# Respread of the output-norm chain and rebuilt tail of the FFN pipeline: last tile's FP4 work and the last two output norms on VectorE, final two stores on their own semaphore

A Trainium2 kernel in raw Bass, reviewed for correctness before it was run.

## The reference

~~~python
import numpy as np
import jax
import jax.numpy as jnp
def _softmax(x, axis=-1):
    return jax.nn.softmax(x, axis=axis)
def _gelu(x):
    return jax.nn.gelu(x, approximate=True)
def _silu(x):
    return jax.nn.silu(x)
def _sigmoid(x):
    return jax.nn.sigmoid(x)
def _layernorm(x, axis=-1, eps=1e-05):
    m = jnp.mean(x, axis=axis, keepdims=True)
    v = jnp.var(x, axis=axis, keepdims=True)
    return (x - m) / jnp.sqrt(v + eps)
def _scatter_add(tgt, idx, src, axis=0):
    return tgt.at[idx].add(src)
def _segment_sum(src, seg, n):
    return jax.ops.segment_sum(src, seg, n)
kernel_name = 'mk_seq_postln_d1_jaxref_r4_a4c088'
def setup_inputs(seed: int=0):
    np.random.seed(seed)
    _w = jnp.asarray
    def _L0_attn_setup():
        import jax, jax.numpy as jnp
        import numpy as np
        B, T, HS = (2, 512, 256)
        QK, VD, NH = (256, 512, 8)
        HD_QK, HD_V = (QK // NH, VD // NH)
        SCALE_BASE = 512.0
        EPS = 1e-05
        def _xpos(q, k, offset=0):
            L, D = (q.shape[1], q.shape[-1])
            half = D // 2
            scale_vec = (jnp.arange(0, D, 2, dtype=jnp.float32) + 0.4 * D) / (1.4 * D)
            pos = jnp.arange(L + offset, dtype=jnp.float32)
            scale = scale_vec[None, :] ** (pos[:, None] / SCALE_BASE)
            inv_freq = 1.0 / 10000.0 ** (jnp.arange(half, dtype=jnp.float32) / half)
            sinus = pos[:, None] * inv_freq[None, :]
            sin, cos = (jnp.sin(sinus), jnp.cos(sinus))
            scale, sin, cos = (scale[-L:], sin[-L:], cos[-L:])
            def dup(m):
                return jnp.repeat(m, 2, axis=-1)
            def rot(x):
                x1, x2 = (x[..., ::2], x[..., 1::2])
                return jnp.stack((-x2, x1), axis=-1).reshape(x.shape)
            def apply(x, s):
                return x * dup(cos * s) + rot(x) * dup(sin * s)
            return (apply(q, scale), apply(k, 1.0 / scale))
        def _reference_tuple_inner(hidden_states, w_qkv, w_gated, w_proj, decay):
            Bsz, L, _ = hidden_states.shape
            qkv = hidden_states @ w_qkv.T
            q, k, v = (qkv[..., :QK], qkv[..., QK:2 * QK], qkv[..., 2 * QK:])
            q, k = _xpos(q, k)
            q = q.reshape(Bsz, L, NH, HD_QK).transpose(0, 2, 1, 3)
            k = k.reshape(Bsz, L, NH, HD_QK).transpose(0, 2, 1, 3)
            v = v.reshape(Bsz, L, NH, HD_V).transpose(0, 2, 1, 3)
            idx = jnp.arange(L)
            expo = idx[:, None] - idx[None, :]
            causal = expo >= 0
            dm = jnp.where(causal[None], decay[:, None, None] ** jnp.where(causal, expo, 0).astype(jnp.float32)[None], 0.0)
            scale = HD_QK ** (-0.5)
            retention = jnp.einsum('bhtd,bhsd->bhts', q, k) * scale * dm[None]
            out = jnp.einsum('bhts,bhsv->bhtv', retention, v)
            curr_kv = jnp.einsum('bhsd,bhsv,hs->bhdv', k, v, dm[:, -1, :])
            x = out.transpose(0, 2, 1, 3).reshape(Bsz, L, NH, HD_V)
            mu = x.mean(-1, keepdims=True)
            var = ((x - mu) ** 2).mean(-1, keepdims=True)
            normed = ((x - mu) / jnp.sqrt(var + EPS)).reshape(Bsz, L, VD)
            gate = jax.nn.silu(hidden_states @ w_gated.T)
            y = gate * normed @ w_proj.T
            return (y, curr_kv)
        key = jax.random.key(seed)
        ks = jax.random.split(key, 4)
        hidden_states = jax.random.normal(ks[0], (B, T, HS), dtype=jnp.float32)
        w_qkv = jax.random.normal(ks[1], (2 * QK + VD, HS), dtype=jnp.float32) * 0.02
        w_gated = jax.random.normal(ks[2], (VD, HS), dtype=jnp.float32) * 0.02
        w_proj = jax.random.normal(ks[3], (HS, VD), dtype=jnp.float32) * 0.02
        decay = jnp.asarray(1.0 - np.exp(np.linspace(np.log(1 / 32), np.log(1 / 128), NH)), dtype=jnp.float32)
        return {'hidden_states': hidden_states, 'w_qkv': w_qkv, 'w_gated': w_gated, 'w_proj': w_proj, 'decay': decay}
    _L0_attn_in = _L0_attn_setup()
    def _L0_ffn_setup():
        import jax, jax.numpy as jnp
        import numpy as np
        BLOCK = 16
        _GRID = jnp.array([0.0, 0.5, 1.0, 1.5, 2.0, 3.0, 4.0, 6.0], dtype=jnp.float32)
        _MID = jnp.array([0.25, 0.75, 1.25, 1.75, 2.5, 3.5, 5.0], dtype=jnp.float32)
        def fp4_quant_dequant(x):
            shape = x.shape
            xb = x.reshape(shape[:-1] + (shape[-1] // BLOCK, BLOCK))
            scale = jnp.max(jnp.abs(xb), axis=-1, keepdims=True) / 6.0
            scale = jnp.maximum(scale, jnp.float32(1e-12))
            xn = xb / scale
            idx = jnp.searchsorted(_MID, jnp.abs(xn))
            q = _GRID[idx] * jnp.sign(xn) * scale
            return q.reshape(shape)
        def fp4_linear(x, w):
            xq = fp4_quant_dequant(x)
            wq = fp4_quant_dequant(w)
            return jnp.einsum('bsk,nk->bsn', xq, wq)
        key = jax.random.key(seed)
        k1, k2, k3, k4 = jax.random.split(key, 4)
        H, I = (256, 704)
        x = jax.random.normal(k1, (4, 1024, H), dtype=jnp.float32)
        w_gate = jax.random.normal(k2, (I, H), dtype=jnp.float32) * 0.02
        w_up = jax.random.normal(k3, (I, H), dtype=jnp.float32) * 0.02
        w_down = jax.random.normal(k4, (H, I), dtype=jnp.float32) * 0.02
        return {'x': x, 'w_gate': w_gate, 'w_up': w_up, 'w_down': w_down}
    _L0_ffn_in = _L0_ffn_setup()
    _d = {'L0_attn_hidden_states': _L0_attn_in['hidden_states'], 'L0_attn_w_qkv': _L0_attn_in['w_qkv'], 'L0_attn_w_gated': _L0_attn_in['w_gated'], 'L0_attn_w_proj': _L0_attn_in['w_proj'], 'L0_attn_decay': _L0_attn_in['decay'], 'L0_ffn_w_gate': _L0_ffn_in['w_gate'], 'L0_ffn_w_up': _L0_ffn_in['w_up'], 'L0_ffn_w_down': _L0_ffn_in['w_down']}
    _x0 = _d['L0_attn_hidden_states']
    _d['L0_attn_hidden_states'] = jax.random.normal(jax.random.fold_in(jax.random.key(seed), 1), (2, 2048, 256), dtype=_x0.dtype)
    del _x0
    return _d
def reference(L0_attn_hidden_states, L0_attn_w_qkv, L0_attn_w_gated, L0_attn_w_proj, L0_attn_decay, L0_ffn_w_gate, L0_ffn_w_up, L0_ffn_w_down):
    def _L0_attn_ref(hidden_states, w_qkv, w_gated, w_proj, decay):
        import jax, jax.numpy as jnp
        import numpy as np
        B, T, HS = (2, 512, 256)
        QK, VD, NH = (256, 512, 8)
        HD_QK, HD_V = (QK // NH, VD // NH)
        SCALE_BASE = 512.0
        EPS = 1e-05
        def _xpos(q, k, offset=0):
            L, D = (q.shape[1], q.shape[-1])
            half = D // 2
            scale_vec = (jnp.arange(0, D, 2, dtype=jnp.float32) + 0.4 * D) / (1.4 * D)
            pos = jnp.arange(L + offset, dtype=jnp.float32)
            scale = scale_vec[None, :] ** (pos[:, None] / SCALE_BASE)
            inv_freq = 1.0 / 10000.0 ** (jnp.arange(half, dtype=jnp.float32) / half)
            sinus = pos[:, None] * inv_freq[None, :]
            sin, cos = (jnp.sin(sinus), jnp.cos(sinus))
            scale, sin, cos = (scale[-L:], sin[-L:], cos[-L:])
            def dup(m):
                return jnp.repeat(m, 2, axis=-1)
            def rot(x):
                x1, x2 = (x[..., ::2], x[..., 1::2])
                return jnp.stack((-x2, x1), axis=-1).reshape(x.shape)
            def apply(x, s):
                return x * dup(cos * s) + rot(x) * dup(sin * s)
            return (apply(q, scale), apply(k, 1.0 / scale))
        def _reference_tuple_inner(hidden_states, w_qkv, w_gated, w_proj, decay):
            Bsz, L, _ = hidden_states.shape
            qkv = hidden_states @ w_qkv.T
            q, k, v = (qkv[..., :QK], qkv[..., QK:2 * QK], qkv[..., 2 * QK:])
            q, k = _xpos(q, k)
            q = q.reshape(Bsz, L, NH, HD_QK).transpose(0, 2, 1, 3)
            k = k.reshape(Bsz, L, NH, HD_QK).transpose(0, 2, 1, 3)
            v = v.reshape(Bsz, L, NH, HD_V).transpose(0, 2, 1, 3)
            idx = jnp.arange(L)
            expo = idx[:, None] - idx[None, :]
            causal = expo >= 0
            dm = jnp.where(causal[None], decay[:, None, None] ** jnp.where(causal, expo, 0).astype(jnp.float32)[None], 0.0)
            scale = HD_QK ** (-0.5)
            retention = jnp.einsum('bhtd,bhsd->bhts', q, k) * scale * dm[None]
            out = jnp.einsum('bhts,bhsv->bhtv', retention, v)
            curr_kv = jnp.einsum('bhsd,bhsv,hs->bhdv', k, v, dm[:, -1, :])
            x = out.transpose(0, 2, 1, 3).reshape(Bsz, L, NH, HD_V)
            mu = x.mean(-1, keepdims=True)
            var = ((x - mu) ** 2).mean(-1, keepdims=True)
            normed = ((x - mu) / jnp.sqrt(var + EPS)).reshape(Bsz, L, VD)
            gate = jax.nn.silu(hidden_states @ w_gated.T)
            y = gate * normed @ w_proj.T
            return (y, curr_kv)
        return _reference_tuple_inner(hidden_states, w_qkv, w_gated, w_proj, decay)[0]
    def _L0_ffn_ref(x, w_gate, w_up, w_down):
        import jax, jax.numpy as jnp
        import numpy as np
        BLOCK = 16
        _GRID = jnp.array([0.0, 0.5, 1.0, 1.5, 2.0, 3.0, 4.0, 6.0], dtype=jnp.float32)
        _MID = jnp.array([0.25, 0.75, 1.25, 1.75, 2.5, 3.5, 5.0], dtype=jnp.float32)
        def fp4_quant_dequant(x):
            shape = x.shape
            xb = x.reshape(shape[:-1] + (shape[-1] // BLOCK, BLOCK))
            scale = jnp.max(jnp.abs(xb), axis=-1, keepdims=True) / 6.0
            scale = jnp.maximum(scale, jnp.float32(1e-12))
            xn = xb / scale
            idx = jnp.searchsorted(_MID, jnp.abs(xn))
            q = _GRID[idx] * jnp.sign(xn) * scale
            return q.reshape(shape)
        def fp4_linear(x, w):
            xq = fp4_quant_dequant(x)
            wq = fp4_quant_dequant(w)
            return jnp.einsum('bsk,nk->bsn', xq, wq)
        gate = fp4_linear(x, w_gate)
        y = fp4_linear(x, w_up)
        h = jax.nn.silu(gate) * y
        return fp4_linear(h, w_down)
    x = L0_attn_hidden_states
    x = _layernorm(x + _L0_attn_ref(x, L0_attn_w_qkv, L0_attn_w_gated, L0_attn_w_proj, L0_attn_decay), axis=-1)
    x = _layernorm(x + _L0_ffn_ref(x, L0_ffn_w_gate, L0_ffn_w_up, L0_ffn_w_down), axis=-1)
    return x
_drawn_inputs = setup_inputs
def setup_inputs(seed=0):
    import zlib
    import numpy as np
    out = dict(_drawn_inputs(seed))
    spreads = {}
    factors = {}
    for name, (base, spread) in spreads.items():
        noise = np.random.default_rng([zlib.crc32(name.encode()), seed]).standard_normal(out[name].shape)
        drawn = base * np.exp(spread * noise) if base else spread * noise
        out[name] = jnp.asarray(drawn.astype(out[name].dtype))
    for name, factor in factors.items():
        out[name] = (out[name] * factor).astype(out[name].dtype)
    return out
~~~

## The kernel before

This version passed the check below.

Parts that the change does not touch are left out, as marked.

~~~python
from contextlib import ExitStack
import numpy as np
import concourse.bass as bass
from concourse import mybir
from concourse.alu_op_type import AluOpType as ALU
F32 = mybir.dt.float32
BF16 = mybir.dt.bfloat16
F32R = mybir.dt.float32r
U32 = mybir.dt.uint32
I32 = mybir.dt.int32
ACT = mybir.ActivationFunctionType
AX = mybir.AxisListType
P = 128
BATCH, SEQ, DM = 2, 2048, 256
QK, VD, HEADS = 256, 512, 8
DQ, DV = QK // HEADS, VD // HEADS
FF = 704
BLOCK = 16
KC = DM // P
CHUNKS = SEQ // P
TILES = BATCH * CHUNKS
PAIRS = QK // 2
GROUPS = 2
PER = HEADS // GROUPS
WIN = 2 * QK + 2 * VD
BANK = 512
GU = 2 * FF
GU_TILES = GU // P
VC = VD // P
FC = -(-FF // P)
F_AT = [min(P * c, FF - P) for c in range(FC)]
F_OLD = FC * P - FF
EPS = 1e-5
FP4_MAX, SCALE_MIN = 6.0, 1e-12
TIE_DOWN = 1.0 + 2.0 ** -22
EXPONENT = 0x7F800000
ROUNDER_BY, ROUNDER_FROM = 0.75 * 2.0 ** 22, 1.125 * 2.0 ** 22
FP4_STEPS = 6
SIZE_BY, SIZE_FROM = 2.0 ** 22, 1.5 * 2.0 ** 22
H_STEPS = 4
ROOT_A = (8.0 / 3.0) ** 0.2
ROOT_GUESS = 0x5F1FFFF9
ROOT_K = 0.703952253 / ROOT_A
ROOT_C = 0.703952253 * 2.38924456 / ROOT_A
ROOT_1 = -(10.0 / 3.0) / ROOT_A ** 2
ROOT_2 = 5.0 / ROOT_A ** 4
POW_STEPS = 2 + P.bit_length() - 1
POW_PITCH = 264
LOOP_FROM, LOOP_TO = 4, TILES // 2 - 1
PIECES = LOOP_TO - LOOP_FROM
W4 = GU_TILES * DM + KC * FF
PIECE = W4 // PIECES
assert PIECE * PIECES == W4 and PIECE % BLOCK == 0
NORMS = HEADS + 1
ZEROED = 4
WARM = 5
LAG = 3
NORM_STEPS = 8
QUAD = 4
QUAD_STEPS = 12
def slot(h):
    return 2 * (h % PER) + h // PER
def retention_ffn(nc, x_tok, x_feat, w_in, w_proj, w_gu, w_down, decay, tables, eye, pow_dram, out):
    with ExitStack() as ctx:
        def sb(name, shape, dt=F32):
            return ctx.enter_context(nc.sbuf_tensor(name, shape, dt))
        def psum(name, shape):
            return ctx.enter_context(nc.psum_tensor(name, shape, F32))
        def sem(name):
            return ctx.enter_context(nc.semaphore(name))
# ... lines 71 to 161 left out
        v_mean_ready, v_centred = sem("v_mean_ready"), sem("v_centred")
        cos_done, sin_done, rot_ready = sem("cos_done"), sem("sin_done"), sem("rot_ready")
        turned, qkT_ready, rowtile_done = sem("turned"), sem("qkT_ready"), sem("rowtile_done")
        scores_done, ret_ready = sem("scores_done"), sem("ret_ready")
        qd_ready, kd_ready = sem("qd_ready"), sem("kd_ready")
        out_done, upd_done = sem("out_done"), sem("upd_done")
        state_summed, state_placed = sem("state_summed"), sem("state_placed")
        squared, opened_ready, heads_summed, resid_stats_done, resid_summed = (
            sem(s) for s in ("squared", "opened_ready", "heads_summed", "resid_stats_done", "resid_summed"))
        joint_step = sem("joint_step")
        rstd_ready, joint_ready, gated_ready = sem("rstd_ready"), sem("joint_ready"), sem("gated_ready")
        gated_turned, gatedT_ready, gatedT_lo_ready, y_done = (sem(s) for s in ("gated_turned", "gatedT_ready", "gatedT_lo_ready", "y_done"))
        wproj_hi_ready, wproj_lo_ready = sem("wproj_hi_ready"), sem("wproj_lo_ready")
        resid_done, x1_ready = sem("resid_done"), sem("x1_ready")
        w_turned, w_hi_ready, w_lo_ready = sem("w_turned"), sem("w_hi_ready"), sem("w_lo_ready")
        xT_done, xq_hi_ready, xq_lo_ready = sem("xT_done"), sem("xq_hi_ready"), sem("xq_lo_ready")
        gu_done = [sem(f"gu{j}_done") for j in range(3)]
        silu_done = [sem("silu0_done"), sem("silu1_done")]
        h_done = sem("h_done")
        hT_done, hT_hi_ready, hT_lo_ready, z_done = sem("hT_done"), sem("hT_hi_ready"), sem("hT_lo_ready"), sem("z_done")
        resid2_done, stats2_done, quad_step = sem("resid2_done"), sem("stats2_done"), sem("quad_step")
        quad_ready, out_ready, xq_ready = sem("quad_ready"), sem("out_ready"), sem("xq_ready")
        pow_rows = bass.AP(tensor=pow_dram.tensor, offset=0, ap=[[POW_PITCH, HEADS + 1], [1, POW_PITCH]])
        flip = wgu_lo[:, 0, 0:(HEADS + 1) * P].bitcast(F32).rearrange("p (h t) -> p h t", t=P)
        xt_dram = x_tok.rearrange("b (c p) k -> c b p k", p=P)
        xf_dram = x_feat.rearrange("b (k p) (c t) -> c b p k t", p=P, t=P)
        tab_dram = tables.rearrange("(c p) f w j -> c p f w j", p=P)
        out_dram = out.rearrange("b (c p) k -> c b p k", p=P)
        w4_gu = w4[:, 0:GU_TILES * DM].rearrange("p (r k) -> p r k", k=DM)
        w4_down = w4[:, GU_TILES * DM:W4].rearrange("p (r k) -> p r k", k=FF)
        raw, wproj = views(x1[:].rearrange("p t k -> p (t k)"), (KC, WIN), (VC, DM))
        GU_COLS = [(BANK * j, min(BANK, GU - BANK * j)) for j in range(3)]
        G1 = FF - BANK
        U1 = BANK - G1
        GU_GROUPS = [(c, r, min(4, GU_TILES - r)) for c in range(KC) for r in range(0, GU_TILES, 4)]
        W_GROUPS = len(GU_GROUPS) + FC // 2
        W_PARTS = [range(0, 3), range(3, 5), range(5, W_GROUPS)]
        flat = lambda t: t.rearrange("p g t -> p (g t)")
        turned_h, fresh_up = flat(score)[:, 0:FC * P], flat(proj[:, 1:3])[:, G1:G1 + FF]
        head_cols = lambda t: t.rearrange("p (h v) -> p h v", v=DV)
        x1_flat, steps_flat, scales_flat = (t[:].rearrange("p t k -> p (t k)") for t in (x1, x_steps, x_scales))
        over_blocks = lambda t: t.rearrange("p (b e) -> p b e", e=BLOCK)
        spread = lambda t: t.unsqueeze(2).to_broadcast([P, t.shape[1], BLOCK])
# ... lines 205 to 244 left out
        def _(sp):
            def load_xf(c, b):
                n = 2 * c + b
                need(sp, x_hi_ready, n - 1)
                need(sp, x_lo_ready, n - 1)
                sp.dma_start(xf[:, b], xf_dram[c, b]).then_inc(ld_xf[b], 16)
            def load_xt(c, b):
                need(sp, resid_done, 2 * c + b - 1)
                sp.dma_start(xt[:, b], xt_dram[c, b]).then_inc(ld_xt[b], 16)
            def load_tab(c):
                need(sp, cos_done, 2 * c)
                need(sp, sin_done, 2 * c)
                sp.dma_start(tab[:], tab_dram[c]).then_inc(ld_tab, 16)
            sp.dma_start(dcol[:], decay.rearrange("(h a) -> h a", a=1)).then_inc(ld_decay, 16)
            load_xf(0, 0)
            load_xf(0, 1)
            load_tab(0)
            sp.dma_start(ident[:], eye).then_inc(ld_const, 16)
            sp.wait_ge(pow_step, POW_STEPS)
            sp.dma_start(pow_rows, powers[:]).then_inc(pow_saved, 16)
            sp.wait_ge(pow_saved, 16)
            sp.dma_start(flip, bass.AP(tensor=pow_dram.tensor, offset=1, ap=[[1, P], [POW_PITCH, HEADS + 1], [1, P]])).then_inc(ld_flip, 16)
            for j in range(PER):
                src = bass.AP(tensor=pow_dram.tensor, offset=j * POW_PITCH + P + 1,
                             ap=[[0, DQ], [PER * POW_PITCH, GROUPS], [1, P]])
                sp.dma_start(dq[DQ * j:DQ * (j + 1)], src).then_inc(ld_dq, 16)
            load_xf(1, 0)
            load_xf(1, 1)
            sp.dma_start(wproj[:], w_proj.rearrange("(c p) n -> p c n", p=P)).then_inc(ld_proj, 16)
            sp.dma_start(w4_gu, w_gu.rearrange("(r p) k -> p r k", p=P)).then_inc(ld_w4, 16)
            sp.dma_start(w4_down, w_down.rearrange("(r p) k -> p r k", p=P)).then_inc(ld_w4, 16)
            load_tab(1)
            def load_chunk(c):
                load_xf(c + 1, 0)
                load_xf(c + 1, 1)
                load_tab(c + 1)
                for b in range(2):
                    load_xt(c - 1, b)
            load_chunk(1)
            with sp.Fori(2, CHUNKS - 1) as c:
                load_chunk(c)
            for c in (CHUNKS - 2, CHUNKS - 1):
                for b in range(2):
                    load_xt(c, b)
            def store(c, b):
                sp.wait_ge(out_ready, 2 * c + b + 1)
                sp.dma_start(out_dram[c, b], x1[:, 2 * c + b]).then_inc(stored[b], 16)
            with sp.Fori(0, CHUNKS) as c:
                for b in range(2):
                    store(c, b)
            for b in range(2):
                sp.wait_ge(stored[b], 16 * CHUNKS)
        @block.scalar
        def _(act):
            for j in (1, 0, 2):
                cols = slice(BANK * j, BANK * (j + 1))
                act.dma_start(raw[:, :, cols], w_in.rearrange("(c p) n -> p c n", p=P)[:, :, cols]).then_inc(ld_win[j], 16)
            def split_x(n, b):
                act.wait_ge(ld_xf[b], loads(n, b))
                need(act, g_done, n - 1)
                act.activation(x_hi[:, b], xf[:, b], ACT.Copy).then_inc(x_hi_ready, 1)
            def copy_gatedT(n):
                act.wait_ge(gated_turned, n + 1)
                need(act, y_done, n)
                act.activation(gatedT_hi[:], turn[:], ACT.Copy).then_inc(gatedT_ready, 1)
            def round_x_from(n):
                act.wait_ge(x_fp4["step"], FP4_STEPS // 2 * (n - 2))
                part = x_fp4["rounder"][:, 0, 0:width(n)]
                act.activation(part, part, ACT.Copy, bias=ROUNDER_FROM, scale=ROUNDER_BY).then_inc(x_fp4["rounder_ready"], 2)
            def round_w_from(piece):
                act.wait_ge(w_fp4["step"], FP4_STEPS * (piece + 1))
                part = w_fp4["rounder"][:, 0]
                act.activation(part, part, ACT.Copy, bias=ROUNDER_FROM, scale=ROUNDER_BY).then_inc(w_fp4["rounder_ready"], 1)
            def size_h(n, b):
                act.wait_ge(h_fp4["step"], H_STEPS * (n + 1))
                act.activation(h_size[:, b], h_unit[:, b], ACT.Abs, scale=SIZE_BY).then_inc(h_fp4["rounder_ready"], 1)
            def copy_qkT(n):
                act.wait_ge(turned, n + 1)
# ... lines 323 to 333 left out
            def square_heads(n):
                act.wait_ge(out_done, n + 1)
                need(act, heads_summed, n)
                act.activation(squares[:], mixed[:], ACT.Square, scale=DV ** -0.5).then_inc(squared, 1)
            def normalise_heads(n, b):
                act.wait_ge(rstd_ready, n + 2 - b)
# ... lines 340 to 345 left out
            def norm_x1(n):
                act.wait_ge(joint_ready, n)
                for row, t in enumerate((n - 5, n - 4)):
                    if valid(t):
                        act.activation(x1[:, t], resid[:, 1 - row], ACT.Identity, bias=shift[:, row], scale=rstd[:, row, 0:1]).then_inc(x1_ready, 1)
            def place_state(n, b):
                act.wait_ge(state_summed, n + 1)
# ... lines 353 to 399 left out
            def turn_weights(group):
# ... lines 401 to 409 left out
                if old < BANK:
                    act.activation(wdown_hi[F_OLD:P, c + 1], src[F_OLD:P, old:BANK], ACT.Copy).then_inc(w_hi_ready, 1)
            def split_xq(n, b):
                act.wait_ge(xT_done, n + 1)
                need(act, gu_done[2], n - 1)
                need(act, xq_lo_ready, n)
                act.activation(xq_hi[:, b].rearrange("p c t -> p (c t)"), turn[:, 0:DM], ACT.Copy).then_inc(xq_hi_ready, 1)
            def open_ffn(n, part):
# ... lines 418 to 420 left out
                act.activation(silu[:, cols[0]:cols[1]], proj[:, part, 0:cols[1] - cols[0]], ACT.Silu).then_inc(silu_done[part], 1)
            def split_h(n, b):
                act.wait_ge(hT_done, n + 1)
                need(act, z_done, n - 1)
                act.activation(hT_hi[:, b], turned_h, ACT.Copy).then_inc(hT_hi_ready, 1)
            def norm_out(n, slot, ready):
                act.wait_ge(quad_ready, ready)
                act.activation(x1[:, n], x1[:, n], ACT.Identity, bias=quad["shift"][:, slot:slot + 1], scale=quad["rstd"][:, slot:slot + 1]).then_inc(out_ready, 1)
            def ffn_body(n, k):
                b = k % 2
                if valid(n):
                    open_ffn(n, 0)
                if valid(n + 1):
                    split_xq(n + 1, 1 - b)
                if valid(n - 3):
                    split_h(n - 3, 1 - b)
                if valid(n):
                    open_ffn(n, 1)
                if valid(n - 1):
                    size_h(n - 1, 1 - b)
                if k == 3 and valid(n - 11) and valid(n):
                    for slot in (0, 1):
                        norm_out(n - 11 + slot, slot, n - 7)
                if k == 0 and valid(n - 12) and valid(n - 1):
                    for slot in (2, 3):
                        norm_out(n - 12 + slot, slot, n - 8)
                if isinstance(n, int) and n == TILES + 1:
                    for slot in range(QUAD):
                        norm_out(TILES - 2 * QUAD + slot, slot, TILES - QUAD)
                elif isinstance(n, int) and n == TILES + 2:
                    for slot in (0, 1):
                        norm_out(TILES - QUAD + slot, slot, TILES - 2)
                elif isinstance(n, int) and n >= TILES + 3:
                    norm_out(n - 5, (n - 5) % QUAD, n - 4)
            def finish(n):
                if n < LAG:
                    copy_gatedT(TILES - LAG + n)
                if n < 2:
                    normalise_heads(TILES - 2 + n, n)
                if n == 0:
                    norm_x1(TILES)
                elif n == 2:
                    round_x_from(TILES)
                elif n == 4:
                    norm_x1(TILES + 2)
                elif n == 6:
                    round_x_from(TILES + 2)
                    norm_x1(TILES + 4)
                    round_x_from(TILES + 4)
            both_loops(act, body, ffn_body, finish)
        @block.vector
        def _(dve):
            dve.memset(state_bd[:], 0.0).then_inc(zeroed, 1)
            dve.memset(powers[:], 0.0).then_inc(zeroed, 1)
            dve.memset(state[:], 0.0).then_inc(zeroed, 1)
            dve.memset(moments[:], 1.0).then_inc(zeroed, 1)
            dve.memset(w_fp4["scale"][:], 0.0).then_inc(w_fp4["ready"], 1)
            dve.wait_ge(zeroed, ZEROED)
            dve.memset(powers[:, P:P + 1], 1.0).then_inc(pow_step, 1)
# ... lines 480 to 495 left out
            def rotate_sum(n, b):
# ... lines 497 to 503 left out
                dve.tensor_tensor(half[:, :, :, 0], part(qk_cos, 0), part(qk_sin, 1), ALU.subtract)
                dve.tensor_tensor(half[:, :, :, 1], part(qk_cos, 1), part(qk_sin, 0), ALU.add).then_inc(rot_ready, 1)
            def decay_q(n):
                dve.wait_ge(qkT_ready, n + 1)
# ... lines 508 to 519 left out
            def add_resid(n, b):
                dve.wait_ge(y_done, n + 1)
                dve.wait_ge(ld_xt[b], loads(n, b))
                need(dve, x1_ready, n - 1)
                dve.tensor_tensor(resid[:, b], y, xt[:, b], ALU.add).then_inc(resid_done, 1)
            def resid_stats(n, b):
                dve.wait_ge(resid_done, n + 1)
# ... lines 527 to 532 left out
            def sum_squares(n, b):
                need(dve, resid_stats_done, n - LAG + 1)
                need(dve, joint_ready, n - b)
                dve.wait_ge(squared, n + 1)
                dve.tensor_reduce(moments[:, b, 2:2 + HEADS], head_cols(squares[:]), AX.X, ALU.add).then_inc(heads_summed, 1)
            def resid_moments(n, b):
                dve.bn_aggr(moments[:, b, 0:2], stats[:]).then_inc(resid_summed, 1)
# ... lines 540 to 553 left out
            def joint_var(n):
                if valid(n - 2):
                    dve.wait_ge(heads_summed, n)
                need(dve, resid_summed, n - 3 if not isinstance(n, int) else min(n - 3, TILES))
                dve.tensor_scalar(columns_of(n, var[:]), columns_of(n, moments[:, :, 1:1 + NORMS]), EPS, None, ALU.add).then_inc(joint_step, 1)
            def joint_guess(n):
                dve.wait_ge(joint_step, joint_done(n) + 1)
                dve.tensor_scalar(columns_of(n, root[:]).bitcast(I32), columns_of(n, var[:]).bitcast(I32), -0.5, float(ROOT_GUESS),
                                  ALU.mult, ALU.add).then_inc(joint_step, 1)
            def joint_square(n):
                dve.wait_ge(joint_step, joint_done(n) + 2)
# ... lines 565 to 570 left out
            def joint_fine(n):
                dve.wait_ge(joint_step, joint_done(n) + 4)
                dve.scalar_tensor_tensor(columns_of(n, fine[:]), columns_of(n, rsq[:]), ROOT_C, columns_of(n, root[:]),
                                         ALU.add, ALU.mult).then_inc(joint_step, 1)
            def joint_fine_square(n):
                dve.wait_ge(joint_step, joint_done(n) + 5)
# ... lines 577 to 581 left out
            def joint_poly(n):
                dve.wait_ge(joint_step, joint_done(n) + 7)
                g = columns_of(n, rsq[:])
                dve.scalar_tensor_tensor(columns_of(n, poly[:]), g, ROOT_1, g, ALU.add, ALU.mult).then_inc(joint_step, 1)
            def joint_root(n):
                dve.wait_ge(joint_step, joint_done(n) + 8)
                need(dve, gated_ready, n - 2 if not isinstance(n, int) else min(n - 2, TILES))
                need(dve, x1_ready, n - 5)
                dve.scalar_tensor_tensor(columns_of(n, rstd[:]), columns_of(n, poly[:]), ROOT_2, columns_of(n, fine[:]),
                                         ALU.add, ALU.mult).then_inc(rstd_ready, 2)
            def joint_shift(n):
                dve.wait_ge(rstd_ready, n)
                dve.scalar_tensor_tensor(shift[:], moments[:, :, 0:1], -1.0, rstd[:, :, 0:1], ALU.mult, ALU.mult).then_inc(joint_ready, 2)
            def x_max(n):
                dve.wait_ge(x1_ready, n - 3 if not isinstance(n, int) else min(n - 3, TILES))
                at = slice(0, width(n) // BLOCK)
                dve.tensor_reduce(x_fp4["amax"][:, at], over_blocks(columns(x1_flat, n)), AX.X, ALU.max, apply_absolute_value=True).then_inc(
                    x_fp4["step"], 1)
            def x_done(n):
# ... lines 601 to 607 left out
            def x_inverse(n):
                at = slice(0, width(n) // BLOCK)
                dve.wait_ge(x_fp4["step"], x_done(n) + 2)
                dve.reciprocal(x_fp4["inv"][:, at], x_fp4["inv"][:, at]).then_inc(x_fp4["step"], 1)
            def x_unit(n):
                need(dve, x_fp4["ready"], n - 4)
# ... lines 614 to 732 left out
            dve.wait_ge(ld_win[1], 16)
            dve.tensor_reduce(per_head, v_cols, AX.X, ALU.add).then_inc(v_mean_ready, 1)
            dve.wait_ge(v_mean_ready, 1)
            for c in range(KC):
# ... lines 737 to 741 left out
            def turn_weights(group):
# ... lines 743 to 758 left out
                last.then_inc(w_lo_ready, 1)
            def split_h(n, b):
                dve.wait_ge(hT_hi_ready, n + 1)
                need(dve, z_done, n - 1)
                dve.tensor_tensor(hT_lo[:, b], turned_h, hT_hi[:, b].bitcast(F32), ALU.subtract).then_inc(hT_lo_ready, 1)
            def add_out(n, b):
                dve.wait_ge(z_done, n + 1)
                if isinstance(n, int) and n == 0:
                    dve.wait_ge(x1_ready, TILES - LAG)
                dve.tensor_tensor(x1[:, n], z_of(b), x1[:, n], ALU.add).then_inc(resid2_done, 1)
            def out_stats(n, slot):
                dve.wait_ge(resid2_done, n + 1)
                dve.bn_stats(stats2[:, slot], x1[:, n]).then_inc(stats2_done, 1)
            def quad_moments(last, slots):
                dve.wait_ge(stats2_done, last + 1)
                for slot in slots:
                    done = dve.bn_aggr(moments2[:, slot], stats2[:, slot])
                done.then_inc(quad_step, 3)
            def among(slots):
                return slice(slots[0], slots[-1] + 1)
            def quad_var(done, slots):
                at = among(slots)
                dve.wait_ge(quad_step, done + 3)
                dve.tensor_scalar(quad["var"][:, at], moments2[:, at, 1], EPS, None, ALU.add).then_inc(quad_step, 1)
            def quad_guess(done, slots):
                at = among(slots)
                dve.wait_ge(quad_step, done + 4)
                dve.tensor_scalar(quad["root"][:, at].bitcast(I32), quad["var"][:, at].bitcast(I32), -0.5, float(ROOT_GUESS),
                                  ALU.mult, ALU.add).then_inc(quad_step, 1)
            def quad_square(done, slots):
                at = among(slots)
                dve.wait_ge(quad_step, done + 5)
                dve.tensor_tensor(quad["rsq"][:, at], quad["root"][:, at], quad["root"][:, at], ALU.mult).then_inc(quad_step, 1)
            def quad_product(done, slots):
                at = among(slots)
                dve.wait_ge(quad_step, done + 6)
                dve.scalar_tensor_tensor(quad["rsq"][:, at], quad["rsq"][:, at], -ROOT_K, quad["var"][:, at], ALU.mult, ALU.mult).then_inc(quad_step, 1)
            def quad_fine(done, slots):
                at = among(slots)
                dve.wait_ge(quad_step, done + 7)
                dve.scalar_tensor_tensor(quad["fine"][:, at], quad["rsq"][:, at], ROOT_C, quad["root"][:, at], ALU.add, ALU.mult).then_inc(quad_step, 1)
            def quad_fine_square(done, slots):
                at = among(slots)
                dve.wait_ge(quad_step, done + 8)
                dve.tensor_tensor(quad["rsq"][:, at], quad["fine"][:, at], quad["fine"][:, at], ALU.mult).then_inc(quad_step, 1)
            def quad_fine_product(done, slots):
                at = among(slots)
                dve.wait_ge(quad_step, done + 9)
                dve.tensor_tensor(quad["rsq"][:, at], quad["rsq"][:, at], quad["var"][:, at], ALU.mult).then_inc(quad_step, 1)
            def quad_poly(done, slots):
                at = among(slots)
                dve.wait_ge(quad_step, done + 10)
                dve.scalar_tensor_tensor(quad["poly"][:, at], quad["rsq"][:, at], ROOT_1, quad["rsq"][:, at], ALU.add, ALU.mult).then_inc(quad_step, 1)
            def quad_root(done, slots, first):
                at = among(slots)
                dve.wait_ge(quad_step, done + 11)
                need(dve, out_ready, first)
                dve.scalar_tensor_tensor(quad["rstd"][:, at], quad["poly"][:, at], ROOT_2, quad["fine"][:, at], ALU.add, ALU.mult).then_inc(quad_step, 1)
            def quad_shift(done, slots):
                at = among(slots)
                dve.wait_ge(quad_step, done + 12)
                dve.scalar_tensor_tensor(quad["shift"][:, at], moments2[:, at, 0], -1.0, quad["rstd"][:, at], ALU.mult, ALU.mult).then_inc(
                    quad_ready, len(slots))
            def whole_chain(last, done, slots, first):
                quad_moments(last, slots)
                quad_var(done, slots)
# ... lines 825 to 830 left out
                quad_poly(done, slots)
                quad_root(done, slots, first)
                quad_shift(done, slots)
            def split_xq(n, b):
                dve.wait_ge(xq_hi_ready, n + 1)
                dve.tensor_tensor(xq_lo[:, b].rearrange("p c t -> p (c t)"), turn[:, 0:DM],
                                  xq_hi[:, b].rearrange("p c t -> p (c t)").bitcast(F32), ALU.subtract).then_inc(xq_lo_ready, 1)
            def gate_up(n):
                for part in silu_done:
                    dve.wait_ge(part, n + 1)
                dve.wait_ge(gu_done[2], n + 1)
                need(dve, h_fp4["step"], H_STEPS * n)
                dve.tensor_tensor(h, fresh_up, silu, ALU.mult).then_inc(h_done, 1)
            def split_gated(n):
                dve.wait_ge(gatedT_ready, n + 1)
                need(dve, y_done, n)
                dve.tensor_tensor(gatedT_lo[:], turn[:], gatedT_hi[:].bitcast(F32), ALU.subtract).then_inc(gatedT_lo_ready, 1)
            def ffn_body(n, k):
                b = k % 2
                slots = range(QUAD)
                out, quant = valid(n - 5), valid(n - 1)
                first = n - QUAD - (QUAD + k)
                spread_chain = (not isinstance(n, int) or n < TILES) and valid(first)
                done = QUAD_STEPS // QUAD * first
                if out:
                    add_out(n - 5, 1 - b)
                if quant:
                    dve.wait_ge(h_done, n)
                    h_max(n - 1)
                if out:
                    out_stats(n - 5, (k - 5) % QUAD)
                if quant:
                    h_scale(n - 1, 1 - b)
                if spread_chain and k == 0:
                    quad_moments(n - 5, slots)
                if quant:
                    h_inverse(n - 1, 1 - b)
                if spread_chain:
                    if k == 1:
                        quad_var(done, slots)
                    elif k == 2:
                        quad_fine(done, slots)
                    elif k == 3:
                        quad_root(done, slots, first)
                if valid(n + 1):
                    split_xq(n + 1, 1 - b)
                if spread_chain:
                    if k == 1:
                        quad_guess(done, slots)
                    elif k == 2:
                        quad_fine_square(done, slots)
                    elif k == 3:
                        quad_shift(done, slots)
                if valid(n - 3):
                    split_h(n - 3, 1 - b)
                if spread_chain:
                    if k == 1:
                        quad_square(done, slots)
                    elif k == 2:
                        quad_fine_product(done, slots)
                if valid(n):
                    gate_up(n)
                if spread_chain:
                    if k == 1:
                        quad_product(done, slots)
                    elif k == 2:
                        quad_poly(done, slots)
                if quant:
                    h_shift(n - 1, 1 - b)
                    h_round(n - 1, 1 - b)
                if isinstance(n, int) and n == TILES:
                    whole_chain(TILES - 5, QUAD_STEPS * (TILES // QUAD - 2), slots, TILES - 2 * QUAD)
                elif isinstance(n, int) and n == TILES + 2:
                    whole_chain(TILES - 3, QUAD_STEPS * (TILES // QUAD - 1), range(0, 2), TILES - QUAD)
                elif isinstance(n, int) and n >= TILES + 3:
                    whole_chain(n - 5, QUAD_STEPS * (TILES // QUAD + n - TILES - 3), range((n - 5) % QUAD, (n - 5) % QUAD + 1), TILES - QUAD)
            def joint_chain(n):
                joint_var(n)
                joint_guess(n)
                joint_square(n)
                joint_product(n)
                joint_fine(n)
                joint_fine_square(n)
                joint_fine_product(n)
                joint_poly(n)
                joint_root(n)
                joint_shift(n)
            def quantise_x(n):
                x_scale(n)
                x_inverse(n)
                x_unit(n)
                x_exponent(n)
            def finish(n):
                if n == 0:
                    joint_chain(TILES)
                if n < LAG:
                    split_gated(TILES - LAG + n)
# ... lines 928 to 946 left out
        def _(pool):
# ... lines 948 to 964 left out
            def round_x1(n):
                unit, rounder = (x_fp4[k][:, 0, 0:width(n)] for k in ("unit", "rounder"))
                pool.wait_ge(x_fp4["rounder_ready"], n - 2)
                pool.tensor_tensor(unit, unit, rounder, ALU.add).then_inc(x_fp4["rounded"], 2)
                pool.wait_ge(x_fp4["rounded"], n - 2)
                pool.tensor_tensor(columns(steps_flat, n), unit, rounder, ALU.subtract).then_inc(x_fp4["ready"], 2)
            def split_x(n, b):
                pool.wait_ge(x_hi_ready, n + 1)
                need(pool, g_done, n - 1)
                pool.tensor_tensor(x_lo[:, b], xf[:, b], x_hi[:, b].bitcast(F32), ALU.subtract).then_inc(x_lo_ready, 1)
            def round_w4(piece):
                unit, rounder = w_fp4["unit"][:, 0], w_fp4["rounder"][:, 0]
                pool.wait_ge(w_fp4["rounder_ready"], piece + 1)
                pool.tensor_tensor(unit, unit, rounder, ALU.add).then_inc(w_fp4["rounded"], 1)
                pool.wait_ge(w_fp4["rounded"], 2 * piece + 1)
                pool.tensor_tensor(unit, unit, rounder, ALU.subtract).then_inc(w_fp4["rounded"], 1)
                pool.wait_ge(w_fp4["rounded"], 2 * piece + 2)
                pool.tensor_tensor(over_blocks(w4[:, bass.ds(piece * PIECE, PIECE)]), over_blocks(unit), spread(w_fp4["scale"][:, 0]),
                                   ALU.mult).then_inc(w_fp4["ready"], 1)
            def body(n, b, piece):
                if carried(n):
# ... lines 986 to 996 left out
            def split_win_gate():
                cols = slice(2 * BANK, WIN)
                pool.wait_ge(win_hi_ready, 3)
                pool.tensor_tensor(win_lo[:, :, cols], raw[:, :, cols], win_hi[:, :, cols].bitcast(F32), ALU.subtract).then_inc(win_lo_ready[2], 1)
            split_x(0, 0)
            split_win_gate()
            split_x(1, 1)
            def rescale_x(n, b):
                pool.wait_ge(x_fp4["ready"], n + 2 + b)
                need(pool, xT_done, n - 1)
                pool.tensor_tensor(over_blocks(xq[:, b]), over_blocks(x_steps[:, n]), spread(x_scales[:, n]), ALU.mult).then_inc(xq_ready, 1)
            def h_to_unit(n, b):
                pool.wait_ge(h_fp4["step"], H_STEPS * n + 3)
                need(pool, h_fp4["rounded"], n - 1)
                pool.tensor_tensor(over_blocks(h_unit[:, b]), over_blocks(h), spread(h_fp4["inv"][:]), ALU.mult).then_inc(h_fp4["step"], 1)
            def rescale_h(n, b):
                need(pool, hT_done, n - 1)
                pool.wait_ge(h_fp4["rounded"], n + 1)
                pool.tensor_tensor(over_blocks(hq[:, b]), over_blocks(h_steps[:, b]), spread(h_fp4["scale"][:, b]), ALU.mult).then_inc(h_fp4["ready"], 1)
            def ffn_body(n, k):
                b = k % 2
                if valid(n - 1):
                    h_to_unit(n - 1, 1 - b)
                if valid(n + 2):
                    rescale_x(n + 2, b)
                if valid(n - 1):
                    rescale_h(n - 1, 1 - b)
            def finish(n):
                if n == 0:
                    round_x1(TILES - 2)
                elif n == 2:
                    round_x1(TILES)
                elif n == 6:
                    round_x1(TILES + 2)
                    round_x1(TILES + 4)
            both_loops(pool, body, ffn_body, finish)
        @block.tensor
        def _(pe):
            def accumulate(dst, parts):
                for k, (lhs, rhs) in enumerate(parts):
                    last = pe.matmul(dst, lhs, rhs, start=k == 0, stop=k == len(parts) - 1)
                return last
            def wide(dst, lhs_hi, lhs_lo, rhs_hi, rhs_lo, cols):
                return accumulate(dst, [(lhs[:, c], rhs[:, c, cols]) for lhs, rhs in
                                        ((lhs_hi, rhs_hi), (lhs_hi, rhs_lo), (lhs_lo, rhs_hi)) for c in range(KC)])
            def project(n, b, part, done):
                if isinstance(n, int) and n == 0:
# ... lines 1044 to 1110 left out
            def project_out(n):
# ... lines 1112 to 1114 left out
                need(pe, resid_done, n)
                pe.wait_ge(state_summed, n + LAG + 1 if not isinstance(n, int) else min(n + LAG + 1, TILES - BATCH))
                accumulate(y, [(t[:, P * c:P * (c + 1)], w[:, c]) for t, w in
                               ((gatedT_hi, wproj_hi), (gatedT_hi, wproj_lo), (gatedT_lo, wproj_hi)) for c in range(VC)]).then_inc(y_done, 1)
# ... lines 1119 to 1155 left out
            def turn_weights(group):
                if group == 0:
                    pe.wait_ge(w_fp4["ready"], PIECES + 1)
                    for left in (rot_ready, v_copied, gate_ready, ret_ready):
                        pe.wait_ge(left, TILES)
# ... lines 1161 to 1171 left out
                last.then_inc(w_turned, 1)
            def gate_up(n, b, j):
                lo, width = GU_COLS[j]
                if j == 0:
# ... lines 1176 to 1229 left out
def kernel(L0_attn_hidden_states, L0_attn_w_qkv, L0_attn_w_gated, L0_attn_w_proj, L0_attn_decay,
# ... lines 1231 to 1249 left out
    args = [nc.dram_tensor(f"in_{k}", v.shape, F32, kind="ExternalInput").ap() for k, v in ins.items()]
    pow_dram = nc.dram_tensor("pow_dram", (HEADS, P, POW_PITCH), F32, kind="Internal").ap()
    out = nc.dram_tensor("out", x.shape, F32, kind="ExternalOutput").ap()
# ... lines 1253 to 1256 left out
~~~

## The change

The version spreads the per-quad inverse-square-root chain more evenly over the four FFN bodies and shortens the drain after the last tile. For tile 31 VectorE takes over the FP4 scaling and rescaling that GpSimd does for the other tiles. The last four tiles share one four-wide chain, after which ScalarE normalises tiles 28 and 29 while VectorE normalises tiles 30 and 31. VectorE signals its two through `last_ready`, and the sync queue stores them after a loop that is one chunk shorter.

~~~diff
--- before.py
+++ after.py
@@ -179,8 +179,9 @@
         silu_done = [sem("silu0_done"), sem("silu1_done")]
         h_done = sem("h_done")
         hT_done, hT_hi_ready, hT_lo_ready, z_done = sem("hT_done"), sem("hT_hi_ready"), sem("hT_lo_ready"), sem("z_done")
         resid2_done, stats2_done, quad_step = sem("resid2_done"), sem("stats2_done"), sem("quad_step")
+        last_ready = sem("last_ready")
         quad_ready, out_ready, xq_ready = sem("quad_ready"), sem("out_ready"), sem("xq_ready")
         pow_rows = bass.AP(tensor=pow_dram.tensor, offset=0, ap=[[POW_PITCH, HEADS + 1], [1, POW_PITCH]])
         flip = wgu_lo[:, 0, 0:(HEADS + 1) * P].bitcast(F32).rearrange("p (h t) -> p h t", t=P)
         xt_dram = x_tok.rearrange("b (c p) k -> c b p k", p=P)
@@ -288,11 +289,14 @@
                     load_xt(c, b)
             def store(c, b):
                 sp.wait_ge(out_ready, 2 * c + b + 1)
                 sp.dma_start(out_dram[c, b], x1[:, 2 * c + b]).then_inc(stored[b], 16)
-            with sp.Fori(0, CHUNKS) as c:
+            with sp.Fori(0, CHUNKS - 1) as c:
                 for b in range(2):
                     store(c, b)
+            for b in range(2):
+                sp.wait_ge(last_ready, b + 1)
+                sp.dma_start(out_dram[CHUNKS - 1, b], x1[:, TILES - 2 + b]).then_inc(stored[b], 16)
             for b in range(2):
                 sp.wait_ge(stored[b], 16 * CHUNKS)
         @block.scalar
         def _(act):
@@ -440,19 +444,20 @@
                     size_h(n - 1, 1 - b)
                 if k == 3 and valid(n - 11) and valid(n):
                     for slot in (0, 1):
                         norm_out(n - 11 + slot, slot, n - 7)
-                if k == 0 and valid(n - 12) and valid(n - 1):
+                if k == 0 and valid(n - 12) and valid(n):
                     for slot in (2, 3):
                         norm_out(n - 12 + slot, slot, n - 8)
-                if isinstance(n, int) and n == TILES + 1:
+                if n == TILES + 1:
+                    for slot in (2, 3):
+                        norm_out(TILES - 3 * QUAD + slot, slot, TILES - 2 * QUAD)
+                elif n == TILES + 2:
                     for slot in range(QUAD):
                         norm_out(TILES - 2 * QUAD + slot, slot, TILES - QUAD)
-                elif isinstance(n, int) and n == TILES + 2:
+                elif n == TILES + QUAD:
                     for slot in (0, 1):
-                        norm_out(TILES - QUAD + slot, slot, TILES - 2)
-                elif isinstance(n, int) and n >= TILES + 3:
-                    norm_out(n - 5, (n - 5) % QUAD, n - 4)
+                        norm_out(TILES - QUAD + slot, slot, TILES)
             def finish(n):
                 if n < LAG:
                     copy_gatedT(TILES - LAG + n)
                 if n < 2:
@@ -848,63 +853,104 @@
             def ffn_body(n, k):
                 b = k % 2
                 slots = range(QUAD)
                 out, quant = valid(n - 5), valid(n - 1)
-                first = n - QUAD - (QUAD + k)
-                spread_chain = (not isinstance(n, int) or n < TILES) and valid(first)
+                first = n - 2 * QUAD - k
+                chain = valid(first) and n < TILES
                 done = QUAD_STEPS // QUAD * first
+                if n > TILES:
+                    return last_bodies(n, b, slots)
                 if out:
                     add_out(n - 5, 1 - b)
                 if quant:
                     dve.wait_ge(h_done, n)
                     h_max(n - 1)
                 if out:
-                    out_stats(n - 5, (k - 5) % QUAD)
+                    out_stats(n - 5, (n - 5) % QUAD)
                 if quant:
                     h_scale(n - 1, 1 - b)
-                if spread_chain and k == 0:
-                    quad_moments(n - 5, slots)
-                if quant:
-                    h_inverse(n - 1, 1 - b)
-                if spread_chain:
-                    if k == 1:
-                        quad_var(done, slots)
-                    elif k == 2:
-                        quad_fine(done, slots)
-                    elif k == 3:
-                        quad_root(done, slots, first)
-                if valid(n + 1):
-                    split_xq(n + 1, 1 - b)
-                if spread_chain:
-                    if k == 1:
-                        quad_guess(done, slots)
+                if chain:
+                    if k == 0:
+                        quad_moments(n - 5, slots)
+                    elif k == 1:
+                        quad_square(done, slots)
                     elif k == 2:
                         quad_fine_square(done, slots)
                     elif k == 3:
-                        quad_shift(done, slots)
+                        quad_root(done, slots, first)
+                if quant:
+                    h_inverse(n - 1, 1 - b)
+                if n == TILES:
+                    h_to_unit(n - 1, 1 - b)
+                if valid(n + 1):
+                    split_xq(n + 1, 1 - b)
                 if valid(n - 3):
                     split_h(n - 3, 1 - b)
-                if spread_chain:
-                    if k == 1:
-                        quad_square(done, slots)
+                if valid(n):
+                    gate_up(n)
+                if chain:
+                    if k == 0:
+                        quad_var(done, slots)
+                    elif k == 1:
+                        quad_product(done, slots)
                     elif k == 2:
                         quad_fine_product(done, slots)
-                if valid(n):
-                    gate_up(n)
-                if spread_chain:
-                    if k == 1:
-                        quad_product(done, slots)
+                    elif k == 3:
+                        quad_shift(done, slots)
+                if n == TILES:
+                    quad_moments(n - 5, slots)
+                    quad_var(done, slots)
+                    quad_guess(done, slots)
+                    quad_square(done, slots)
+                if quant:
+                    h_shift(n - 1, 1 - b)
+                if chain:
+                    if k == 0:
+                        quad_guess(done, slots)
+                    elif k == 1:
+                        quad_fine(done, slots)
                     elif k == 2:
                         quad_poly(done, slots)
                 if quant:
-                    h_shift(n - 1, 1 - b)
                     h_round(n - 1, 1 - b)
-                if isinstance(n, int) and n == TILES:
-                    whole_chain(TILES - 5, QUAD_STEPS * (TILES // QUAD - 2), slots, TILES - 2 * QUAD)
-                elif isinstance(n, int) and n == TILES + 2:
-                    whole_chain(TILES - 3, QUAD_STEPS * (TILES // QUAD - 1), range(0, 2), TILES - QUAD)
-                elif isinstance(n, int) and n >= TILES + 3:
-                    whole_chain(n - 5, QUAD_STEPS * (TILES // QUAD + n - TILES - 3), range((n - 5) % QUAD, (n - 5) % QUAD + 1), TILES - QUAD)
+                if n == TILES:
+                    rescale_h(n - 1, 1 - b)
+            def last_bodies(n, b, slots):
+                done = QUAD_STEPS * (TILES // QUAD - 2)
+                if n == TILES + 1:
+                    split_h(TILES - 2, 0)
+                    add_out(TILES - 4, 0)
+                    out_stats(TILES - 4, 0)
+                    quad_product(done, slots)
+                    quad_fine(done, slots)
+                    quad_fine_square(done, slots)
+                    quad_fine_product(done, slots)
+                elif n == TILES + 2:
+                    add_out(TILES - 3, 1)
+                    split_h(TILES - 1, 1)
+                    out_stats(TILES - 3, 1)
+                    quad_poly(done, slots)
+                    quad_root(done, slots, TILES - 2 * QUAD)
+                    quad_shift(done, slots)
+                else:
+                    add_out(n - 5, 1 - b)
+                    out_stats(n - 5, (n - 5) % QUAD)
+                if n == TILES + QUAD:
+                    whole_chain(TILES - 1, done + QUAD_STEPS, slots, TILES - QUAD)
+                    for t in (TILES - 2, TILES - 1):
+                        norm_last(t, t % QUAD)
+            def norm_last(n, slot):
+                dve.wait_ge(quad_ready, TILES)
+                dve.tensor_scalar(x1[:, n], x1[:, n], quad["rstd"][:, slot:slot + 1], quad["shift"][:, slot:slot + 1],
+                                  ALU.mult, ALU.add).then_inc(last_ready, 1)
+            def h_to_unit(n, b):
+                dve.wait_ge(h_fp4["step"], H_STEPS * n + 3)
+                dve.wait_ge(h_fp4["rounded"], n - 1)
+                dve.tensor_tensor(over_blocks(h_unit[:, b]), over_blocks(h), spread(h_fp4["inv"][:]), ALU.mult).then_inc(h_fp4["step"], 1)
+            def rescale_h(n, b):
+                dve.wait_ge(hT_done, n - 1)
+                dve.wait_ge(h_fp4["rounded"], n + 1)
+                dve.tensor_tensor(over_blocks(hq[:, b]), over_blocks(h_steps[:, b]), spread(h_fp4["scale"][:, b]), ALU.mult).then_inc(h_fp4["ready"], 1)
             def joint_chain(n):
                 joint_var(n)
                 joint_guess(n)
                 joint_square(n)
@@ -1014,13 +1060,13 @@
                 pool.wait_ge(h_fp4["rounded"], n + 1)
                 pool.tensor_tensor(over_blocks(hq[:, b]), over_blocks(h_steps[:, b]), spread(h_fp4["scale"][:, b]), ALU.mult).then_inc(h_fp4["ready"], 1)
             def ffn_body(n, k):
                 b = k % 2
-                if valid(n - 1):
+                if valid(n - 1) and n < TILES:
                     h_to_unit(n - 1, 1 - b)
                 if valid(n + 2):
                     rescale_x(n + 2, b)
-                if valid(n - 1):
+                if valid(n - 1) and n < TILES:
                     rescale_h(n - 1, 1 - b)
             def finish(n):
                 if n == 0:
                     round_x1(TILES - 2)
~~~

## The check

The check is the build for the chip, then a run in the instruction-level simulator with its race detector on. The run must end, and the outputs must be finite and agree with the reference within bounds. The ways it can end:

A. it passes
B. a data race: two accesses to the same memory (SBUF, PSUM or DRAM) that nothing orders, a PSUM bank conflict among them
C. a semaphore race: a wait that different increments can meet, or an increment or clear that is not ordered with a wait and can change what the wait sees
D. deadlock or hang: instructions wait on each other for ever, whether the build finds the cycle, the simulator stops, or the run times out
E. NaN or inf turns up in an output or on the way
F. wrong values: finite, but they differ from the reference by more than the check allows
G. a read of memory that was never written or still holds another tile's data, or an access out of bounds
H. the build refuses the kernel: no space, an operand or instruction that the hardware rules do not allow, or a check of the builder such as low-precision accumulation
I. the chip stops the program with an error

## The review, before the run

Constants: TILES = 32, QUAD = 4, QUAD_STEPS = 12. The last FFN body is n = 36.

**Quad chain, checked.**
- Each quad adds 3 + 9 = 12 to `quad_step` and 4 to `quad_ready`. The new order is moments/var/guess at k=0, square/product/fine at k=1, fine_square/fine_product/poly at k=2 and root/shift at k=3. It keeps the waits `done+3` to `done+12` in sequence.
- Six quads run by n=31, so `quad_step` is 72. At n=32 `done` = 3·24 = 72, and moments through square bring it to 78. `quad_product` waits 78 at n=33. `quad_shift` waits 84 at n=34 and brings `quad_ready` to 28. `whole_chain` at n=36 starts from 84 and ends at 32.
- `stats2` slots: tiles 24–27 are aggregated at n=32 before tile 28 overwrites slot 0 at n=33. Tiles 28–31 fill slots 0–3.

**Output norms and stores, checked.**
- ScalarE norms 20, 21 at n=31, 22, 23 at n=33, 24–27 at n=34 and 28, 29 at n=36. `out_ready` therefore ends at 30, and the shortened store loop waits at most 30.
- The last two stores wait `last_ready` 1 and 2, incremented in order by VectorE alone. Each `stored[b]` still reaches 256.
- Rewrites of `quad["rstd"]` wait `out_ready` 24 and 28, and both are reached without a cycle.
- `norm_last` waits `quad_ready` 32. Its slots 2 and 3 are right, and `x*rstd + shift` is the right form with two fp32 pointer scalars.

**Tail order, checked.** `split_h(30)` now precedes `add_out(28)`. Turning tile 30 should need no output sum later than tile 27, so no cycle appears. The buffer parities passed in `last_bodies` match the tiles.

**Tile 31 on VectorE, memory.**
- `h_unit[:,1]` is protected by `rounded >= 30`, and `hq[:,1]` by `hT_done >= 30`.
- `h_fp4["step"] >= 127` is safe. GpSimd's increment for tile 30 precedes ScalarE's sizing of that tile, which precedes VectorE's rounding of it.

**Tile 31 on VectorE, `h_fp4["ready"]`: least trusted.**
- GpSimd increments it for tiles 0–30 and VectorE now does so for tile 31. TensorE's turn of tile 30 should wait for 31.
- GpSimd's `rescale_h(30)` waits `hT_done >= 29` and `rounded >= 31`.
- VectorE's `rescale_h(31)` waits `dve.wait_ge(hT_done, n - 1)`, which is 30, and `rounded >= 32`, which VectorE raises itself.
- `hT_done >= 30` proves only that tile 29 was turned, so only that GpSimd had finished `rescale_h(29)`.
- The other waits on TensorE and ScalarE that VectorE passes at n=32 are `z_done` 28, `hT_hi_ready` 30 and the rounder signal for tile 31. None follows GpSimd's `rescale_h(30)`.
- The hidden `h_scale` and `h_round` probably wait `ready >= n-1` = 30, because `scale[:, b]` and `h_steps[:, b]` are double-buffered. Only a wait of 31 there would close the gap.
- With 30 increments made, the 31st can then come from GpSimd for tile 30 or from VectorE for tile 31. TensorE's wait for 31 could be met while `hq[:,0]` still holds tile 28. In practice GpSimd wins by a wide margin, so values would come out right, but nothing orders the two increments. The Trainium skill's overview page says engines run in parallel and synchronise only through semaphores. `dve.wait_ge(h_fp4["ready"], n)` before the VectorE rescale would settle it.

**Build risk.** `n < TILES`, `n > TILES`, `n == TILES` and `(n - 5) % QUAD` drop the former `isinstance(n, int)` guards. If the hidden `both_loops` passes a loop register to `ffn_body`, these comparisons could fail or choose the wrong branch. The consistent rewrite suggests `n` is a Python integer there.

**Numerics.** The formulas are unchanged. The last quad uses the same chain, four wide.

Chances: A 35%, B 4%, C 43%, D 5%, E 1%, F 2%, G 1%, H 9%, I 0%.

Forecast: C

## The result

The version failed with a semaphore race.

~~~text
SemaphoreRace: DVE (I-3144) increments semaphore 111:h_ready from 31 to 32 and is not ordered after PE (I-6421)'s wait for it >= 31, which can be met by Pool (I-3660) (incremented it to 31) and also by this update: on hardware the wait may pass after either.
~~~

## The repair

A later version passed the same check. Against the failing version:

~~~diff
--- before.py
+++ after.py
@@ -941,19 +941,19 @@
             def norm_last(n, slot):
                 dve.wait_ge(quad_ready, TILES)
                 dve.tensor_scalar(x1[:, n], x1[:, n], quad["rstd"][:, slot:slot + 1], quad["shift"][:, slot:slot + 1],
                                   ALU.mult, ALU.add).then_inc(last_ready, 1)
             def h_to_unit(n, b):
                 dve.wait_ge(h_fp4["step"], H_STEPS * n + 3)
                 dve.wait_ge(h_fp4["rounded"], n - 1)
                 dve.tensor_tensor(over_blocks(h_unit[:, b]), over_blocks(h), spread(h_fp4["inv"][:]), ALU.mult).then_inc(h_fp4["step"], 1)
             def rescale_h(n, b):
-                dve.wait_ge(hT_done, n - 1)
+                dve.wait_ge(hT_done, n)
                 dve.wait_ge(h_fp4["rounded"], n + 1)
                 dve.tensor_tensor(over_blocks(hq[:, b]), over_blocks(h_steps[:, b]), spread(h_fp4["scale"][:, b]), ALU.mult).then_inc(h_fp4["ready"], 1)
             def joint_chain(n):
                 joint_var(n)
                 joint_guess(n)
                 joint_square(n)
                 joint_product(n)
                 joint_fine(n)
                 joint_fine_square(n)
~~~

## Why

**Fault.** The change gives one completion count two incrementing engines. GpSimd's guard `if valid(n - 1) and n < TILES:` stops its `rescale_h` at tile 30. VectorE gains `if n == TILES:` followed by `rescale_h(n - 1, 1 - b)`, which is tile 31. Both copies end in `.then_inc(h_fp4["ready"], 1)`. This must be the tool's `h_ready`, although its declaration is left out.

**Counts.** TILES is 32. GpSimd's increments for tiles 0 to 30 take the count from 0 to 31. VectorE's increment for tile 31 takes it from 31 to 32. TensorE's wait for `>= 31` is the one for tile 30, the 31st tile; its line is left out.

**What holds VectorE back.** With n = 31 in the new `rescale_h`:
- `dve.wait_ge(hT_done, n - 1)` waits for 30, so TensorE has turned tiles 0 to 29.
- `dve.wait_ge(h_fp4["rounded"], n + 1)` waits for 32, which follows the rounding of tile 31.

Neither says that TensorE has passed its wait for tile 30. VectorE may therefore raise the count to 32 while TensorE still stands at `>= 31`. Increments from two engines, Pool's to 31 and VectorE's to 32, can then both meet that wait, which is what the message says.

`hT_done >= 30` is enough for memory: `hq[:, 1]` was last read for tile 29. It is not enough for the count. The earlier version used the same number in `need(pool, hT_done, n - 1)` and passed. There GpSimd made every increment, in program order, so the increment for tile 31 could not come before that for tile 30. Moving the work to a second engine removed that order.

**Repair.** One line changes, to `dve.wait_ge(hT_done, n)`, which waits for 31. TensorE raises `hT_done` to 31 only after turning tile 30, which comes after its wait for `h_ready >= 31`. VectorE's increment is now ordered after that wait. Before it only GpSimd increments exist, so all 31 are needed for TensorE to pass. This cures the order and does not merely silence the check. It does not close a cycle, since the later version passed; in the shown lines nothing that VectorE does after this wait is needed to turn tile 30, though TensorE's lines are left out. VectorE now stands until tile 30 is turned, at a cost that is not measured.

**Unrelated.** `last_ready`, the shortened store loop, the respread quad chain, `norm_last` and the new `h_to_unit` stay as they were in the repaired version.

**Not settled.** The message says that either increment can meet the wait, but not whether VectorE's increment ever does come before GpSimd's 31st. The shown code has no wait that orders the two; `h_scale`, `h_shift` and `h_round` are left out. In the simulated run GpSimd came first.

## On a chip

Possibly. By the shown code VectorE could make the 31st increment while GpSimd is still writing tile 30 into `hq[:, 0]`; TensorE would then turn incomplete or old values and the output would be wrong without an error. This rests on the code, on the tool's "on hardware the wait may pass after either", and on the Trainium skill's big-picture page, which says that engines run in parallel and synchronise only through semaphores.

## The review in hindsight

The review named the semaphore, the two incrementing engines, the wait for 31 and the letter. The step that decided it was to ask what the inherited wait proves: "`hT_done >= 30` proves only that tile 29 was turned". It then looked for any other wait that would order the increments and found none in the shown lines.

One doubt lies in the remedy. The proposed `dve.wait_ge(h_fp4["ready"], n)` would order VectorE's increment after GpSimd's 31st. It would not order it after TensorE's wait for 31, which is the order that the message names as missing. It should keep the values right, but whether the checker would accept it was not run. The repair that passed waits on TensorE's progress through `hT_done`.

## What to carry to other kernels

When the last trip of a loop moves to another engine, list every semaphore that the moved instruction increments and look for waits that either engine's increments can now meet. A wait that protects the buffer may be one trip too weak for the count, because a single engine's program order had covered the rest. Check that the new incrementer cannot meet a consumer's earlier wait on that semaphore in place of the old engine's increment; here it waits until TensorE has passed that wait, with `hT_done >= n`.
